# A change to a kernel

A Trainium2 kernel in raw Bass. Each change is traced through the code before it is run; then its result is given, and at the end why.

## The inputs

From the reference program:

~~~python
kernel_name = 'mk_conv_attn_hybrid_d2_conv_nchw128_r4_2dc75a'
~~~

The reference program's inputs, by name, type and shape:

~~~text
x: float32 [4, 32, 16, 16]
L0_conv_W_fc: float32 [32, 32]
L0_conv_b_fc: float32 [32]
L0_conv_gamma: float32 [32]
L0_conv_beta: float32 [32]
L1_ffn_sigma: float32 [16]
L1_ffn_phi: float32 [1024, 16]
L1_ffn_M_u: float32 [4, 3, 32, 32]
L1_ffn_M_phi_plus: float32 [4, 16, 32, 32]
L1_ffn_M_phi_minus: float32 [4, 16, 32, 32]
L1_ffn_log_weights: float32 [4]
L1_ffn_gumbel: float32 [4]
~~~

## The kernel

This version passes the check below. Lines that stand in the diff are not repeated here, as marked.

~~~python
from contextlib import ExitStack
import numpy as np
import concourse.bass as bass
from concourse import mybir
ALU = mybir.AluOpType
ACT = mybir.ActivationFunctionType
F32 = mybir.dt.float32
F16 = mybir.dt.float16
I32 = mybir.dt.int32
AX_X = mybir.AxisListType.X
RMAX = bass.bass_isa.ReduceOp.max
B, C, T = 4, 32, 256
P = B * C
HT = T // 2
NX = 4
K = 16
NTAU = 3
PH = P // C
T4 = T // PH
NPAIR = C // 2
BN_EPS = 1e-5
GN_EPS = 1e-5
LN_EPS = 1e-5
RADIUS2 = 16.0 ** 2
USCALE = 256.0
GTOP = 2.0 ** 13
# ... lines 27 to 41 stand in the diff
            return ctx.enter_context(nc.sbuf_tensor(name, shape, dt))
        sems = {}
        def sem(name):
            if name not in sems:
                sems[name] = ctx.enter_context(nc.semaphore("s_" + name))
            return sems[name]
        bank = [ctx.enter_context(nc.psum_tensor(f"bank{i}", [P, 512], F32)) for i in range(4)]
        quad = ctx.enter_context(nc.psum_tensor("quad", [P, 4, 512], F32))
        chainA, chainB, gbank = bank[0], bank[1], bank[2:4]
        x_sb = sb("x_sb", [P, T])
        cst = sb("cst", [P, NCONST])
        sml = sb("sml", [P, NSMALL])
        m_sb = sb("m_sb", [P, C * C])
# ... lines 55 to 71 stand in the diff
        st = sb("st", [P, 8])
        h = sb("h", [P, T])
        hsq = sb("hsq", [P, T])
        sqj = sb("sqj", [P, B, T])
        thr = sb("thr", [P, 2, B])
        hgraph = sb("hgraph", [P, B, 2, T])
        deg = sb("deg", [P, 2, B])
        rdeg = sb("rdeg", [P, 2, B])
        rdegb = sb("rdegb", [P, 2, B, C])
        rdegc = sb("rdegc", [P, T])
        xe = sb("xe", [P, 2, P])
        edgec = sb("edgec", [P, T])
        edget = sb("edget", [P, 2, B, C])
        conv = sb("conv", [P, T])
        bnst = sb("bnst", [P, B, 6])
        y = sb("y", [P, T])
        th = sb("th", [P, T])
        x1 = sb("x1", [P, T])
        xm = sb("xm", [P, T])
        sq = sb("sq", [P, T])
        std = sb("std", [P, 8])
        rstd = sb("rstd", [P, 8])
        rstdb = sb("rstdb", [P, 2, B, C])
# ... lines 95 to 106 stand in the diff
        lmax, lsum, smax, ws, sig, sc, isc, p2, wsel = (tiny[:, n:n + 1] for n in range(9))
        lrec, bnd, fmax = tiny[:, 9:10], tiny[:, 10:11], tiny[:, 11:12]
# ... lines 109 to 115 stand in the diff
        def spots(name):
            names = list(SPOTS)
            a = sum(SPOTS[n] for n in names[:names.index(name)])
            return range(a, a + SPOTS[name])
        assert sum(SPOTS.values()) == NPAIR
# ... lines 121 to 127 stand in the diff
            sp.dma_start(out, res[:, :]).then_inc(sem("out"), 16)
            sp.wait_ge(sem("out"), 16)
# ... lines 130 to 231 stand in the diff
                for q in spots(name):
                    if q == 0:
                        pe.wait_ge(sem("phis"), 1)
                        pe.wait_ge(sem("mbd_a"), PH)
                        pe.wait_ge(sem("mbd_v"), PH)
                    if q >= 2:
                        pe.wait_ge(sem("g_low"), q - 1)
                    for n in range(2):
                        mm = pe.matmul(gbank[q % 2][:, n * T:(n + 1) * T],
# ... lines 241 to 282 stand in the diff
                        pe.wait_ge(sem("compare"), 2 * b + 2)
# ... lines 284 to 302 stand in the diff
            g_psum("silu")
            pe.wait_ge(sem("x1"), 1)
            pe.matmul(quad[:, 0, 0:T], cst[:, CENTER_BD:CENTER_BD + P], x1[:, :], start=True, stop=True)\
              .then_inc(sem("xm_psum"), 1)
            g_psum("ln1")
            def variance(n_th):
                pe.wait_ge(sem("sq"), n_th)
                for n in range(2):
# ... lines 311 to 340 stand in the diff
                    r = slice(32 * b, 32 * b + 32)
                    mm = pe.matmul(quad[32 * j:32 * j + 32, b, 0:T4],
# ... lines 343 to 373 stand in the diff
            step = [0]
            def link(ins):
                step[0] += 1
                ins.then_inc(sem("dve_step"), 1)
                dve.wait_ge(sem("dve_step"), step[0])
# ... lines 379 to 480 stand in the diff
            link(dve.tensor_tensor(conv[:, :], conv[:, :], h[:, :], ALU.add))
# ... lines 482 to 488 stand in the diff
            link(dve.reciprocal(brstd, bstd))
# ... lines 490 to 548 stand in the diff
    same_group = group[:, None] == group[None, :]
    same_chan = chan[:, None] == chan[None, :]
    center = same_chan - 1.0 / C
    k = p % K
    minus = (p // K) % 2
    j = p // (2 * K)
    f = np.arange(T)
    tau = f[None, :] - j[:, None]
    sign = np.where((minus[:, None] == 1) & (tau % 2 == 1), -1.0, 1.0)
    c = np.zeros((P, NCONST))
    c[:, IDENT:IDENT + P] = np.eye(P)
    c[:, CENTER_BD:CENTER_BD + P] = center * same_group
    c[:, CENTER_ALL:CENTER_ALL + P] = center
    c[:, SAME_C:SAME_C + P] = same_chan
# ... lines 563 to 574 stand in the diff
    import concourse.bacc as bacc
    from concourse.bass_utils import run_bass_kernel_spmd
    as_np = np.asarray
    small = np.zeros((P, NSMALL), np.float32)
    for b in range(B):
        small[32 * b:32 * b + 32, P_WT + 32 * b:P_WT + 32 * b + 32] = as_np(L0_conv_W_fc).T
    small[:, P_BIAS:P_BIAS + P] = np.tile(as_np(L0_conv_b_fc), B)
    small[:, P_GAMMA] = np.tile(as_np(L0_conv_gamma), B)
    small[:, P_BETA] = np.tile(as_np(L0_conv_beta), B)
# ... lines 584 to 589 stand in the diff
    for j in range(PH):
        phi4[j, :, :, j:] = phi[:T - j].T
    mu = as_np(L1_ffn_M_u)
    mu4 = np.zeros((PH, C, NX, 2 * PH, C), np.float32)
    for j in range(PH):
        for tap in range(NTAU):
            mu4[j, :, :, j + tap, :] = mu[:, tap].transpose(1, 0, 2)
    ins = {
        "in_x": np.ascontiguousarray(as_np(x)).reshape(P, T),
        "in_consts": constants(),
        "in_small": small,
        "in_mfilt": np.ascontiguousarray(mfilt),
        "in_phi4": phi4.reshape(P, T),
        "in_mu4": mu4.reshape(P, NX * T),
    }
    nc = bacc.Bacc("TRN2", target_bir_lowering=False, num_devices=1)
    aps = [nc.dram_tensor(n, a.shape, mybir.dt.from_np(a.dtype), kind="ExternalInput").ap() for n, a in ins.items()]
    out = nc.dram_tensor("out", (P, T), F32, kind="ExternalOutput").ap()
    stu_hybrid_kernel(nc, *aps, out)
    r = run_bass_kernel_spmd(nc, [ins], core_ids=[0])
    return r.results[0]["out"].reshape(B, C, 16, 16)
~~~

## The check

Each version is built for the chip and then run in the instruction-level simulator with its race detector on. The run must end, and the outputs must be finite and agree with the reference within bounds. A version can fail by a data race, a semaphore race, a deadlock, NaN or inf, wrong values, a read of memory that it has not written, or a refusal by the build. The simulator fills memory that was never written with NaN and refuses most reads of bytes that still belong to an earlier tile. The race detector takes semaphore waits and drains, with what follows from them, as order. Queue order serves between TensorE's matmuls and transposes, except in the row-tile case below; on another engine it does not order a compute instruction's write after an earlier compute instruction's read, whatever the distance. It also counts as data races, when nothing orders them, two engines on one PSUM bank and 32-partition quadrant, reads included; two matmuls from different row tiles of one tiling mode into one bank and quadrant; and two Pool instructions in which different Q7 cores both read or both write the same 16 partitions, the cores being counted from each operand's start partition. A wait on an engine's compute instruction covers its earlier compute instructions. Most reads of SBUF or PSUM bytes last written under another tensor's name are refused, padding included.

## Change 1, to the kernel above

~~~diff
--- before.py
+++ after.py
@@ -27,15 +27,14 @@
 IDENT, CENTER_BD, CENTER_ALL, SAME_C, REP_K = (n * P for n in range(5))
 SIGN = 5 * P
 COL32 = SIGN + T
-COLHALF = COL32 + B
-EXPERT = COLHALF + B
-BMASK = EXPERT + NX
-TMASK = BMASK + B * 6
-FIRST = TMASK + NX * T
-NCONST = FIRST + NX
+BMASK = COL32 + B
+NCONST = BMASK + B * 6
 P_WT, P_BIAS, P_GAMMA, P_BETA, P_SIGMA, P_LOGW, P_GUMBEL = 0, P, 2 * P, 2 * P + 1, 2 * P + 2, 2 * P + 3, 2 * P + 7
-NSMALL = P_GUMBEL + NX
-SPOTS = dict(gram=0, compare=2, edge=2, vert=2, bn=2, silu=2, ln1=2, scores=2, av=2, ln2=0)
+P_EXPERT = P_GUMBEL + NX
+P_RANK = P_EXPERT + NX
+NSMALL = P_RANK + NX
+SPOTS = dict(silu=2, ln1=2, z=4, scores=4, av=4, ln2=0)
+WARM_START, WARM_LN2, WARM_VAR = 8, 2, 5
 def stu_hybrid_kernel(nc, x, consts, small, mfilt, phi4, mu4, out):
     with ExitStack() as ctx:
         def sb(name, shape, dt=F32):
@@ -55,17 +54,19 @@
         phi_sb = sb("phi_sb", [P, T])
         phis = sb("phis", [P, T])
         mu_sb = sb("mu_sb", [P, NX, T])
-        halfblk = sb("halfblk", [P, B, P])
+        halfblk = sb("halfblk", [P, B, P], F16)
+        hq = sb("hq", [P, 2, T], F16)
+        busy = sb("busy", [P, 512], F16)
+        spare = sb("spare", [P, 1])
+        cover = sb("cover", [P, NX])
+        maskp = sb("maskp", [P, B, T4])
         mbd = sb("mbd", [P, C, PH, C])
         eps = sb("eps", [P, 4])
         lg = sb("lg", [P, 8 * NX])
         tiny = sb("tiny", [P, 32])
         rw = sb("rw", [P, P])
-        arm = sb("arm", [P, T])
-        ars = sb("ars", [P, T])
         amax = sb("amax", [P, 4])
         gmax = sb("gmax", [P, 4])
-        maskc = sb("maskc", [P, T])
         gh = sb("gh", [P, T4, PH, C], F16)
         gl = sb("gl", [P, T4, PH, C], F16)
         g01 = sb("g01", [P, T])
@@ -95,12 +96,12 @@
         z = sb("z", [P, T])
         zt = sb("zt", [P, 2, B, C])
         e_sb = sb("e_sb", [P, B, 2, T])
-        den = sb("den", [P, B, 2])
+        den = sb("den", [P, 2, B])
         o_sb = sb("o_sb", [P, T])
         t2 = sb("t2", [P, T])
         u32 = sb("u32", [P, T])
         u2 = sb("u2", [P, 2, B, T4], F16)
-        yb = sb("yb", [P, T])
+        yb = sb("yb", [P, 2, B, T4])
         res = sb("res", [P, T])
         ident = cst[:, IDENT:IDENT + P]
         logits, expl, soft, onehot, wts = (lg[:, n * NX:(n + 1) * NX] for n in range(5))
@@ -109,7 +110,7 @@
         ltmp = lg[:, 5 * NX:6 * NX]
         mean, var, gstd, grstd = (st[:, n:n + 1] for n in range(4))
         bnaff = sb("bnaff", [P, 8])
-        bstd, brstd, ba, bb = (bnaff[:, n + 2:n + 3] for n in range(4))
+        bstd, brstd, ba, bb, ba2, bb2 = (bnaff[:, n + 2:n + 3] for n in range(6))
         rs6 = sb("rs6", [P, 6])
         cs6 = sb("cs6", [P, 6])
         block = ctx.enter_context(nc.Block())
@@ -121,7 +122,7 @@
         @block.sync
         def _(sp):
             sp.dma_start(x_sb[:, :], x).then_inc(sem("x_in"), 16)
-            sp.dma_start(sml[:, :], small).then_inc(sem("small_in"), 16)
+            sp.dma_start(cst[:, :], consts).then_inc(sem("const_in"), 16)
             sp.dma_start(phi_sb[:, :], phi4).then_inc(sem("phi_in"), 16)
             sp.dma_start(mu_sb[:, :, :], mu4.rearrange("p (i f) -> p i f", i=NX)).then_inc(sem("mu_in"), 16)
             sp.wait_ge(sem("res"), 1)
@@ -130,102 +131,113 @@
         @block.gpsimd
         def _(pool):
             pool.memset(halfblk[:, :, :], 0.0).then_inc(sem("zero"), 1)
-            pool.memset(mbd[:, :, :, :], 0.0).then_inc(sem("zero"), 1)
-            pool.wait_ge(sem("zero"), 2)
+            pool.wait_ge(sem("zero"), 1)
             for b in range(B):
                 pool.memset(halfblk[32 * b:32 * b + 32, b, :], 0.5).then_inc(sem("halfblk"), 1)
-            pool.wait_ge(sem("phi_in"), 16)
-            pool.wait_ge(sem("const_in"), 16)
-            pool.wait_ge(sem("halfblk"), B)
-            pool.tensor_tensor(phis[:, :], phi_sb[:, :], cst[:, SIGN:SIGN + T], ALU.mult).then_inc(sem("phis"), 1)
+            pool.memset(mbd[:, :, :, :], 0.0).then_inc(sem("zero"), 1)
+            pool.wait_ge(sem("mu_in"), 16)
+            pool.wait_ge(sem("wts"), 1)
+            pool.wait_ge(sem("zero"), 2)
+            for i in range(NX):
+                pool.tensor_scalar(mu_sb[:, i, :], mu_sb[:, i, :], wts[:, i:i + 1], 0.0, ALU.mult, ALU.add)\
+                    .then_inc(sem("muw"), 1)
+            for i in range(1, NX):
+                pool.wait_ge(sem("muw"), NX + i - 1)
+                pool.tensor_tensor(mu_sb[:, 0, :], mu_sb[:, 0, :], mu_sb[:, i, :], ALU.add).then_inc(sem("muw"), 1)
             pool.wait_ge(sem("amax"), 4)
             pool.partition_all_reduce(gmax[:, :], amax[:, :], P, RMAX).then_inc(sem("gmax"), 1)
+            pool.wait_ge(sem("scale"), 1)
+            pool.wait_ge(sem("gmax"), 1)
+            pool.tensor_scalar(mu_sb[:, 1, :], mu_sb[:, 0, :], sc, 0.0, ALU.mult, ALU.add).then_inc(sem("ars"), 1)
             pool.wait_ge(sem("ars"), 1)
             pool.wait_ge(sem("g_low"), NPAIR)
             ghv = gh[:, 0:2, :, :].rearrange("p m r e -> p (m r e)")
             glv = gl[:, 0:2, :, :].rearrange("p m r e -> p (m r e)")
             pool.tensor_tensor(g01[:, :], ghv, glv, ALU.add).then_inc(sem("g01"), 1)
             pool.wait_ge(sem("g01"), 1)
-            pool.tensor_tensor(g01[:, :], g01[:, :], ars[:, :], ALU.add).then_inc(sem("g01"), 1)
+            pool.tensor_tensor(g01[:, :], g01[:, :], mu_sb[:, 1, :], ALU.add).then_inc(sem("g01"), 1)
             pool.wait_ge(sem("g01"), 2)
-            pool.tensor_copy(ghv, g01[:, :]).then_inc(sem("g01"), 1)
+            pool.tensor_scalar(ghv, g01[:, :], 1.0, 0.0, ALU.mult, ALU.add).then_inc(sem("g01"), 1)
             pool.wait_ge(sem("g01"), 3)
             pool.tensor_tensor(glv, g01[:, :], ghv, ALU.subtract).then_inc(sem("g_ready"), 1)
         @block.scalar
         def _(act):
-            act.dma_start(cst[:, :], consts).then_inc(sem("const_in"), 16)
+            act.dma_start(sml[:, :], small).then_inc(sem("small_in"), 16)
             act.dma_start(m_sb[:, :], mfilt).then_inc(sem("m_in"), 16)
+            def tables(func):
+                act.activation(spare[:, :], eps[:, 0:1], func)
             def g_high(name):
                 for q in spots(name):
                     act.wait_ge(sem("g_psum"), q + 1)
-                    act.wait_ge(sem("scale"), 1)
                     act.activation(gh[:, :, :, 2 * q:2 * q + 2].rearrange("p m r e -> p e (m r)"),
-                                   gbank[q % 2][:, :].rearrange("p (e f) -> p e f", e=2), ACT.Copy, scale=sc)\
+                                   gbank[q % 2][:, :].rearrange("p (e f) -> p e f", e=2), ACT.Copy)\
                        .then_inc(sem("g_high"), 1)
             act.wait_ge(sem("eps"), 1)
+            tables(ACT.Sqrt)
             act.wait_ge(sem("gn_mv"), 1)
             act.activation(gstd, var, ACT.Sqrt, bias=eps[:, 0:1]).then_inc(sem("gn_std"), 1)
             act.wait_ge(sem("small_in"), 16)
             act.activation(sig, sml[:, P_SIGMA:P_SIGMA + 1], ACT.Sqrt).then_inc(sem("sig"), 1)
             act.wait_ge(sem("sig"), 1)
             act.activation(sig, sig, ACT.Sqrt).then_inc(sem("sig"), 1)
+            act.wait_ge(sem("h"), 1)
+            act.activation(hq[:, 0, :], h[:, :], ACT.Square).then_inc(sem("hsq_high"), 1)
             act.wait_ge(sem("logits"), 1)
             act.activation(expl, ltmp, ACT.Exp).then_inc(sem("expl"), 1)
-            act.wait_ge(sem("h"), 1)
-            act.activation(hsq[:, :], h[:, :], ACT.Square).then_inc(sem("hsq"), 1)
             for n, bk in enumerate((chainA, chainB)):
                 act.wait_ge(sem("sqj_psum"), n + 1)
                 act.activation(sqj[:, 2 * n:2 * n + 2, :], bk[:, :].rearrange("p (b t) -> p b t", b=2), ACT.Copy)\
                    .then_inc(sem("sqj"), 1)
+            tables(ACT.Sqrt)
+            act.wait_ge(sem("rdeg"), 1)
+            act.activation(rdegb[:, :, :, :], rdeg[:, :, :].unsqueeze(3).broadcast_to([P, 2, B, C]), ACT.Copy)\
+               .then_inc(sem("rdegb"), 1)
+            act.wait_ge(sem("edge_psum"), 1)
+            act.activation(edgec[:, :], chainA[:, 0:T], ACT.Copy).then_inc(sem("edgec"), 1)
+            act.wait_ge(sem("rdegc_psum"), 1)
+            act.activation(rdegc[:, :], chainA[:, 0:T], ACT.Copy).then_inc(sem("rdegc"), 1)
             act.wait_ge(sem("zero"), 2)
             act.wait_ge(sem("mix_psum"), 2)
-            act.wait_ge(sem("amax"), 4)
+            act.wait_ge(sem("amax"), 2)
             for j in range(PH):
                 act.activation(mbd[32 * j:32 * j + 32, 16:32, j, :],
                                gbank[1][32 * j:32 * j + 32, :].rearrange("p (e d) -> p e d", d=C), ACT.Copy)\
                    .then_inc(sem("mbd_a"), 1)
-            g_high("gram")
-            g_high("compare")
-            g_high("edge")
-            act.wait_ge(sem("edge_psum"), 1)
-            act.activation(edgec[:, :], chainA[:, 0:T], ACT.Copy).then_inc(sem("edgec"), 1)
-            act.wait_ge(sem("rdeg"), 1)
-            act.activation(rdegb[:, :, :, :], rdeg[:, :, :].unsqueeze(3).broadcast_to([P, 2, B, C]), ACT.Copy)\
-               .then_inc(sem("rdegb"), 1)
-            act.wait_ge(sem("rdegc_psum"), 1)
-            act.activation(rdegc[:, :], chainA[:, 0:T], ACT.Copy).then_inc(sem("rdegc"), 1)
-            g_high("vert")
-            g_high("bn")
             act.wait_ge(sem("bn_mv"), 1)
             act.activation(bstd, bnaff[:, 1:2], ACT.Sqrt, bias=eps[:, 1:2]).then_inc(sem("bn_std"), 1)
+            tables(ACT.Exp)
+            act.wait_ge(sem("halves"), 1)
+            act.activation(th[:, :], conv[:, :], ACT.Tanh, scale=ba2, bias=bb2).then_inc(sem("th"), 1)
+            tables(ACT.Sqrt)
             g_high("silu")
-            act.wait_ge(sem("y"), 1)
-            act.activation(th[:, :], y[:, :], ACT.Tanh, scale=0.5).then_inc(sem("th"), 1)
-            g_high("ln1")
             act.wait_ge(sem("xm_psum"), 1)
             act.activation(sq[:, :], quad[:, 0, 0:T], ACT.Square).then_inc(sem("sq"), 1)
+            g_high("ln1")
             act.wait_ge(sem("var_psum"), 1)
             act.activation(std[:, :], chainB[:, 0:8], ACT.Sqrt, bias=eps[:, 2:3]).then_inc(sem("std"), 1)
-            g_high("scores")
+            tables(ACT.Exp)
+            g_high("z")
             act.wait_ge(sem("zt_psum"), 1)
             act.activation(zt[:, :, :, :].rearrange("p h b c -> p (h b c)"), chainB[:, 0:T], ACT.Copy)\
                .then_inc(sem("zt"), 1)
             for b in range(B):
-                act.wait_ge(sem("scores"), b + 1)
-                act.activation(e_sb[:, b, :, :].rearrange("p h t -> p (h t)"), quad[:, b, :], ACT.Exp)\
-                   .then_inc(sem("exp"), 1)
-            g_high("av")
+                for n in range(2):
+                    act.wait_ge(sem("scores"), 2 * b + n + 1)
+                    act.activation(e_sb[:, b, n, :], quad[:, b, n * T:(n + 1) * T], ACT.Exp,
+                                   accum_out=den[:, n, b:b + 1]).then_inc(sem("exp"), 1)
+                if b == 1:
+                    g_high("scores")
+            tables(ACT.Sqrt)
             act.wait_ge(sem("av"), 1)
             act.activation(o_sb[:, :], chainA[:, 0:T], ACT.Copy).then_inc(sem("o"), 1)
-            g_high("ln2")
+            g_high("av")
             act.wait_ge(sem("xm_psum"), 2)
             act.activation(sq[:, :].rearrange("p (b t) -> p b t", b=B), quad[:, :, 0:T4], ACT.Square)\
                .then_inc(sem("sq"), 1)
+            g_high("ln2")
             act.wait_ge(sem("var_psum"), 2)
             act.activation(std[:, :], chainB[:, 0:8], ACT.Sqrt, bias=eps[:, 3:4], scale=USCALE ** -2)\
                .then_inc(sem("std"), 1)
-            act.wait_ge(sem("u32"), 1)
-            act.activation(u2[:, 0, :, :].rearrange("p b t -> p (b t)"), u32[:, :], ACT.Copy).then_inc(sem("u_high"), 1)
         @block.tensor
         def _(pe):
             def g_psum(name):
@@ -241,42 +253,50 @@
                                        mbd[:, 2 * q + n, :, :].rearrange("p j d -> p (j d)"), phis[:, :],
                                        start=True, stop=True)
                     mm.then_inc(sem("g_psum"), 1)
+            def keep_busy(dst, count):
+                for _ in range(count):
+                    pe.matmul(dst, busy[:, 0:P], busy[:, :], start=True, stop=True)
             def turn(dst, src, signal):
                 for n in range(2):
                     mm = pe.transpose(dst[:, n * P:(n + 1) * P], src[:, n * P:(n + 1) * P], ident)
                 mm.then_inc(sem(signal), 1)
-            pe.wait_ge(sem("m_in"), 16)
-            pe.wait_ge(sem("rw"), 1)
-            for n in range(2):
+            def gram(b, src, signal):
+                r = slice(32 * b, 32 * b + 32)
+                for n in range(2):
+                    pe.matmul(quad[:, b, n * T:(n + 1) * T], src[r, n * HT:(n + 1) * HT], src[r, :],
+                              start=True, stop=True).then_inc(sem(signal), 1)
+            def mix(n):
                 pe.matmul(gbank[n][:, :], rw[:, :], m_sb[:, 512 * n:512 * n + 512], start=True, stop=True)\
                   .then_inc(sem("mix_psum"), 1)
-            pe.wait_ge(sem("hsq"), 1)
+            pe.wait_ge(sem("busy"), 1)
+            keep_busy(gbank[1][:, :], WARM_START)
+            pe.wait_ge(sem("h"), 1)
+            gram(0, h, "gram")
+            pe.wait_ge(sem("hsq_high"), 1)
+            pe.wait_ge(sem("hsq_low"), 1)
             pe.wait_ge(sem("halfblk"), B)
             for b in range(B):
-                mm = pe.matmul((chainA, chainB)[b // 2][:, (b % 2) * T:(b % 2) * T + T], halfblk[:, b, :], hsq[:, :],
-                               start=True, stop=True)
+                for part in range(2):
+                    mm = pe.matmul((chainA, chainB)[b // 2][:, (b % 2) * T:(b % 2) * T + T], halfblk[:, b, :],
+                                   hq[:, part, :], start=(part == 0), stop=(part == 1))
                 if b % 2:
                     mm.then_inc(sem("sqj_psum"), 1)
+                if b == 1:
+                    for n in range(2):
+                        for part in range(2):
+                            mm = pe.matmul(gbank[0][:, n * B:(n + 1) * B], hq[:, part, n * HT:(n + 1) * HT],
+                                           halfblk[:, :, 0], start=(part == 0), stop=(part == 1))
+                    mm.then_inc(sem("sqi_psum"), 1)
+            gram(1, h, "gram")
+            gram(2, h, "gram")
+            pe.wait_ge(sem("small_in"), 16)
             for n in range(2):
-                for b in range(B):
-                    r = slice(32 * b, 32 * b + 32)
-                    mm = pe.matmul(quad[:, b, n * T:(n + 1) * T], h[r, n * HT:(n + 1) * HT], h[r, :],
-                                   start=True, stop=True)
-                    mm.then_inc(sem("gram"), 1)
-            pe.wait_ge(sem("sqj"), 1)
-            for n in range(2):
-                mm = pe.matmul(chainA[:, n * B:(n + 1) * B], hsq[:, n * HT:(n + 1) * HT], cst[:, COLHALF:COLHALF + B],
-                               start=True, stop=True)
-            mm.then_inc(sem("sqi_psum"), 1)
-            pe.wait_ge(sem("sqj"), 2)
-            for n in range(2):
-                mm = pe.matmul(chainB[:, n * P:(n + 1) * P], h[:, n * HT:(n + 1) * HT], sml[:, P_WT:P_WT + P],
+                mm = pe.matmul(gbank[1][:, n * P:(n + 1) * P], h[:, n * HT:(n + 1) * HT], sml[:, P_WT:P_WT + P],
                                start=True, stop=True)
             mm.then_inc(sem("xe_psum"), 1)
-            g_psum("gram")
-            g_psum("compare")
+            gram(3, h, "gram")
             pe.wait_ge(sem("xe"), 1)
-            pe.wait_ge(sem("thr"), 1)
+            pe.wait_ge(sem("sqj"), 1)
             for b in range(B):
                 for n in range(2):
                     if n == 0:
@@ -284,19 +304,23 @@
                     mm = pe.matmul(chainA[32 * b:32 * b + 32, 0:T], xe[:, n, 32 * b:32 * b + 32], hgraph[:, b, n, :],
                                    start=(n == 0), stop=(n == 1))
             mm.then_inc(sem("edge_psum"), 1)
-            g_psum("edge")
+            pe.wait_ge(sem("m_in"), 16)
+            pe.wait_ge(sem("rw"), 1)
+            pe.wait_ge(sem("thr"), 1)
+            mix(0)
+            pe.wait_ge(sem("const_in"), 16)
             pe.wait_ge(sem("edgec"), 1)
+            pe.wait_ge(sem("sqj"), 2)
             turn(chainB, edgec, "edget_psum")
             pe.wait_ge(sem("rdegb"), 1)
             turn(chainA, rdegb[:, :, :, :].rearrange("p h b c -> p (h b c)"), "rdegc_psum")
-            g_psum("vert")
+            mix(1)
             pe.wait_ge(sem("edget"), 1)
             for n in range(2):
                 for b in range(B):
                     mm = pe.matmul(quad[32 * b:32 * b + 32, 0, 0:T], edget[:, n, b, :], hgraph[:, b, n, :],
                                    start=(n == 0), stop=(n == 1))
             mm.then_inc(sem("vert_psum"), 1)
-            g_psum("bn")
             pe.wait_ge(sem("bnst"), 1)
             pe.matmul(chainB[:, 0:B * 6], cst[:, SAME_C:SAME_C + P], bnst[:, :, :].rearrange("p b s -> p (b s)"),
                       start=True, stop=True).then_inc(sem("bn_psum"), 1)
@@ -311,30 +335,27 @@
                     mm = pe.matmul(chainB[:, n * B:(n + 1) * B], sq[:, n * P:(n + 1) * P], cst[:, COL32:COL32 + B],
                                    start=True, stop=True)
                 mm.then_inc(sem("var_psum"), 1)
-                pe.wait_ge(sem("rstdb"), n_th)
-                turn(chainA, rstdb[:, :, :, :].rearrange("p h b c -> p (h b c)"), "rstdc_psum")
             variance(1)
+            g_psum("z")
+            pe.wait_ge(sem("rstdb"), 1)
+            turn(chainA, rstdb[:, :, :, :].rearrange("p h b c -> p (h b c)"), "rstdc_psum")
+            pe.wait_ge(sem("z"), 1)
+            gram(0, z, "scores")
+            turn(chainB, z, "zt_psum")
+            gram(1, z, "scores")
             g_psum("scores")
-            pe.wait_ge(sem("z"), 1)
-            for b in range(B):
-                r = slice(32 * b, 32 * b + 32)
-                for n in range(2):
-                    mm = pe.matmul(quad[:, b, n * T:(n + 1) * T], z[r, n * HT:(n + 1) * HT], z[r, :],
-                                   start=True, stop=True)
-                mm.then_inc(sem("scores"), 1)
-                if b == 0:
-                    turn(chainB, z, "zt_psum")
-            g_psum("av")
+            gram(2, z, "scores")
+            gram(3, z, "scores")
             pe.wait_ge(sem("zt"), 1)
             for b in range(B):
-                pe.wait_ge(sem("exp"), b + 1)
+                pe.wait_ge(sem("exp"), 2 * b + 2)
                 for n in range(2):
                     mm = pe.matmul(chainA[32 * b:32 * b + 32, 0:T], zt[:, n, b, :], e_sb[:, b, n, :],
                                    start=(n == 0), stop=(n == 1))
             mm.then_inc(sem("av"), 1)
             pe.wait_ge(sem("rstdb"), 2)
             turn(chainB, rstdb[:, :, :, :].rearrange("p h b c -> p (h b c)"), "rden_psum")
-            g_psum("ln2")
+            g_psum("av")
             pe.wait_ge(sem("t2"), 1)
             for j in range(PH):
                 for b in range(B):
@@ -343,31 +364,36 @@
                                    cst[r, CENTER_ALL + 32 * j:CENTER_ALL + 32 * j + 32], t2[r, j:T:PH],
                                    start=True, stop=True)
             mm.then_inc(sem("xm_psum"), 1)
-            pe.wait_ge(sem("sq"), 2)
-            for n in range(2):
-                mm = pe.matmul(chainB[:, n * B:(n + 1) * B], sq[:, n * P:(n + 1) * P], cst[:, COL32:COL32 + B],
-                               start=True, stop=True)
-            mm.then_inc(sem("var_psum"), 1)
+            g_psum("ln2")
+            keep_busy(gbank[1][:, :], WARM_LN2)
+            variance(2)
+            keep_busy(gbank[1][:, :], WARM_VAR)
             pe.wait_ge(sem("rstdb"), 3)
             turn(chainA, rstdb[:, :, :, :].rearrange("p h b c -> p (h b c)"), "rstdc_psum")
+            pe.wait_ge(sem("xm"), 2)
+            for r in range(PH):
+                pe.matmul(quad[:, r, 0:T4], ident, t2[:, r:T:PH], start=True, stop=False, skip_group_check=True)
+            acc = gbank[0][:, :].rearrange("p (s b t) -> p s b t", s=2, b=B)
+            steps = [*range(2, T4), 0, 1]
+            pe.wait_ge(sem("g_low"), NPAIR)
             pe.wait_ge(sem("u_high"), 1)
+            for m in steps:
+                if m == 0:
+                    pe.wait_ge(sem("g_ready"), 1)
+                pe.matmul(acc[:, 0, :, m:T4], gl[:, m, :, :].rearrange("p r e -> p (r e)"), u2[:, 0, :, 0:T4 - m],
+                          start=(m == steps[0]), stop=False, skip_group_check=True)
             pe.wait_ge(sem("u_low"), 1)
-            pe.wait_ge(sem("g_ready"), 1)
-            acc = gbank[0][:, :].rearrange("p (s b t) -> p s b t", s=2, b=B)
-            for m in range(T4):
-                w = T4 - m
-                pe.matmul(acc[:, :, :, m:T4], gh[:, m, :, :].rearrange("p r e -> p (r e)"), u2[:, :, :, 0:w],
-                          start=(m == 0), stop=False, skip_group_check=True)
-                mm = pe.matmul(acc[:, 0, :, m:T4], gl[:, m, :, :].rearrange("p r e -> p (r e)"), u2[:, 0, :, 0:w],
-                               start=False, stop=(m == T4 - 1), skip_group_check=True)
+            for m in steps:
+                mm = pe.matmul(acc[:, :, :, m:T4], gh[:, m, :, :].rearrange("p r e -> p (r e)"),
+                               u2[:, :, :, 0:T4 - m], start=False, stop=(m == steps[-1]), skip_group_check=True)
             mm.then_inc(sem("stu_psum"), 1)
-            pe.wait_ge(sem("stu"), 1)
-            yv = yb[:, :].rearrange("p (b t) -> p b t", b=B)
+            pe.wait_ge(sem("stu"), 2)
             for b in range(B):
                 for r in range(PH):
                     q = slice(32 * r, 32 * r + 32)
-                    mm = pe.matmul(quad[32 * b:32 * b + 32, r, 0:T4], cst[q, IDENT + 32 * r:IDENT + 32 * r + 32],
-                                   yv[q, b, :], start=True, stop=True)
+                    for part in range(2):
+                        mm = pe.matmul(quad[32 * b:32 * b + 32, r, 0:T4], cst[q, IDENT + 32 * r:IDENT + 32 * r + 32],
+                                       yb[q, part, b, :], start=False, stop=(part == 1), skip_group_check=True)
             mm.then_inc(sem("back"), 1)
         @block.vector
         def _(dve):
@@ -379,102 +405,80 @@
             def g_low(name):
                 for q in spots(name):
                     dve.wait_ge(sem("g_high"), q + 1)
-                    dve.scalar_tensor_tensor(out=gl[:, :, :, 2 * q:2 * q + 2].rearrange("p m r e -> p (m r) e"),
-                                             in0=gbank[q % 2][:, :].rearrange("p (e f) -> p f e", e=2), scalar=sc,
-                                             in1=gh[:, :, :, 2 * q:2 * q + 2].rearrange("p m r e -> p (m r) e"),
-                                             op0=ALU.mult, op1=ALU.subtract).then_inc(sem("g_low"), 1)
+                    dve.tensor_tensor(gl[:, :, :, 2 * q:2 * q + 2].rearrange("p m r e -> p e (m r)"),
+                                      gbank[q % 2][:, :].rearrange("p (e f) -> p e f", e=2),
+                                      gh[:, :, :, 2 * q:2 * q + 2].rearrange("p m r e -> p e (m r)"),
+                                      ALU.subtract).then_inc(sem("g_low"), 1)
             for n, v in enumerate((GN_EPS, BN_EPS, LN_EPS, LN_EPS * USCALE ** -2)):
                 ins = dve.memset(eps[:, n:n + 1], v)
             ins.then_inc(sem("eps"), 1)
+            dve.memset(busy[:, :], 1.0).then_inc(sem("busy"), 1)
             dve.wait_ge(sem("x_in"), 16)
             link(dve.bn_stats(rs6[:, :], x_sb[:, :]))
             dve.bn_aggr(st[:, 0:2], rs6[:, :]).then_inc(sem("gn_mv"), 1)
             dve.wait_ge(sem("gn_std"), 1)
             link(dve.reciprocal(grstd, gstd))
             dve.tensor_scalar(h[:, :], x_sb[:, :], mean, grstd, ALU.subtract, ALU.mult).then_inc(sem("h"), 1)
+            dve.wait_ge(sem("h"), 1)
+            dve.tensor_tensor(hsq[:, :], h[:, :], h[:, :], ALU.mult).then_inc(sem("hsq"), 1)
             dve.wait_ge(sem("small_in"), 16)
             link(dve.tensor_tensor(logits, sml[:, P_LOGW:P_LOGW + NX], sml[:, P_GUMBEL:P_GUMBEL + NX], ALU.add))
             link(dve.reduce_max(lmax, logits, AX_X))
             dve.tensor_scalar(ltmp, logits, lmax, None, ALU.subtract).then_inc(sem("logits"), 1)
+            dve.wait_ge(sem("hsq"), 1)
+            dve.wait_ge(sem("hsq_high"), 1)
+            dve.tensor_tensor(hq[:, 1, :], hsq[:, :], hq[:, 0, :], ALU.subtract).then_inc(sem("hsq_low"), 1)
             dve.wait_ge(sem("expl"), 1)
             link(dve.reduce_sum(lsum, expl, AX_X))
             link(dve.reciprocal(lrec, lsum))
             link(dve.tensor_scalar(soft, expl, lrec, None, ALU.mult))
             link(dve.reduce_max(smax, soft, AX_X))
-            dve.wait_ge(sem("const_in"), 16)
-            link(dve.scalar_tensor_tensor(out=ltmp, in0=soft, scalar=smax, in1=cst[:, FIRST:FIRST + NX],
+            link(dve.scalar_tensor_tensor(out=ltmp, in0=soft, scalar=smax, in1=sml[:, P_RANK:P_RANK + NX],
                                           op0=ALU.is_equal, op1=ALU.mult))
             link(dve.reduce_max(fmax, ltmp, AX_X))
             link(dve.tensor_scalar(onehot, ltmp, fmax, None, ALU.is_equal))
+            dve.wait_ge(sem("sqi_psum"), 1)
+            dve.tensor_scalar(thr[:, :, :].rearrange("p h b -> p (h b)"), gbank[0][:, 0:2 * B], -1.0, RADIUS2 / 2,
+                              ALU.mult, ALU.add).then_inc(sem("thr"), 1)
             link(dve.tensor_tensor(wts, onehot, soft, ALU.subtract))
-            link(dve.tensor_tensor(wts, wts, soft, ALU.add))
-            link(dve.tensor_tensor_reduce(ltmp, wts, cst[:, EXPERT:EXPERT + NX], 1.0, 0.0, ALU.mult, ALU.add, wsel))
-            dve.wait_ge(sem("sig"), 2)
-            link(dve.tensor_tensor(ws, wsel, sig, ALU.mult))
-            dve.tensor_scalar(rw[:, :], cst[:, REP_K:REP_K + P], ws, None, ALU.mult).then_inc(sem("rw"), 1)
-            dve.wait_ge(sem("mu_in"), 16)
-            link(dve.tensor_scalar(arm[:, :], mu_sb[:, 0, :], wts[:, 0:1], None, ALU.mult))
-            for i in range(1, NX):
-                link(dve.scalar_tensor_tensor(out=arm[:, :], in0=mu_sb[:, i, :], scalar=wts[:, i:i + 1], in1=arm[:, :],
-                                              op0=ALU.mult, op1=ALU.add))
-            dve.tensor_reduce(amax[:, 0:1], arm[:, :], AX_X, ALU.max, apply_absolute_value=True).then_inc(sem("amax"), 1)
-            dve.wait_ge(sem("phi_in"), 16)
-            dve.tensor_reduce(amax[:, 1:2], phi_sb[:, :], AX_X, ALU.max, apply_absolute_value=True)\
-               .then_inc(sem("amax"), 1)
-            for n in range(2):
-                dve.wait_ge(sem("mix_psum"), n + 1)
-                dve.tensor_reduce(amax[:, 2 + n:3 + n], gbank[n][:, :], AX_X, ALU.max, apply_absolute_value=True)\
-                   .then_inc(sem("amax"), 1)
-            dve.wait_ge(sem("zero"), 2)
-            for j in range(PH):
-                dve.tensor_copy(mbd[32 * j:32 * j + 32, 0:16, j, :],
-                                gbank[0][32 * j:32 * j + 32, :].rearrange("p (e d) -> p e d", d=C))\
-                   .then_inc(sem("mbd_v"), 1)
-            dve.wait_ge(sem("gmax"), 1)
-            link(dve.tensor_tensor(bnd, gmax[:, 2:3], gmax[:, 3:4], ALU.max))
-            link(dve.scalar_tensor_tensor(out=bnd, in0=bnd, scalar=2.0 * K, in1=gmax[:, 1:2],
-                                          op0=ALU.mult, op1=ALU.mult))
-            link(dve.tensor_scalar(bnd, bnd, gmax[:, 0:1], 1e-30, ALU.add, ALU.max))
-            link(dve.tensor_scalar(p2.bitcast(I32), bnd.bitcast(I32), 0x7F800000, None, ALU.bitwise_and))
-            link(dve.reciprocal(isc, p2))
-            link(dve.tensor_scalar(sc, isc, GTOP / 2, None, ALU.mult))
-            dve.tensor_scalar(isc, p2, 2.0 / GTOP / USCALE, None, ALU.mult).then_inc(sem("scale"), 1)
-            dve.tensor_scalar(ars[:, :], arm[:, :], sc, None, ALU.mult).then_inc(sem("ars"), 1)
-            tm = cst[:, TMASK:TMASK + NX * T].rearrange("p (i t) -> p i t", i=NX)
-            link(dve.tensor_scalar(maskc[:, :], tm[:, 0, :], onehot[:, 0:1], None, ALU.mult))
-            for i in range(1, NX):
-                link(dve.scalar_tensor_tensor(out=maskc[:, :], in0=tm[:, i, :], scalar=onehot[:, i:i + 1],
-                                              in1=maskc[:, :], op0=ALU.mult, op1=ALU.add))
-            dve.wait_ge(sem("scale"), 1)
-            link(dve.tensor_scalar(maskc[:, :], maskc[:, :], isc, None, ALU.mult))
-            dve.wait_ge(sem("sqi_psum"), 1)
-            dve.tensor_scalar(thr[:, :, :].rearrange("p h b -> p (h b)"), chainA[:, 0:2 * B], -1.0, RADIUS2 / 2,
-                              ALU.mult, ALU.add).then_inc(sem("thr"), 1)
-            dve.wait_ge(sem("xe_psum"), 1)
-            dve.tensor_tensor(xe[:, :, :], chainB[:, 0:2 * P].rearrange("p (h f) -> p h f", h=2),
-                              sml[:, P_BIAS:P_BIAS + P].unsqueeze(1).broadcast_to([P, 2, P]), ALU.add)\
-               .then_inc(sem("xe"), 1)
-            g_low("gram")
-            dve.wait_ge(sem("sqj"), 2)
+            dve.tensor_tensor(wts, wts, soft, ALU.add).then_inc(sem("wts"), 1)
+            def weigh():
+                dve.wait_ge(sem("wts"), 1)
+                link(dve.tensor_tensor(ltmp, wts, sml[:, P_EXPERT:P_EXPERT + NX], ALU.mult))
+                link(dve.reduce_sum(wsel, ltmp, AX_X))
+                dve.wait_ge(sem("sig"), 2)
+                link(dve.tensor_tensor(ws, wsel, sig, ALU.mult))
+                dve.wait_ge(sem("const_in"), 16)
+                dve.tensor_scalar(rw[:, :], cst[:, REP_K:REP_K + P], ws, None, ALU.mult).then_inc(sem("rw"), 1)
             dve.wait_ge(sem("thr"), 1)
-            dve.wait_ge(sem("gram"), 2 * B)
             for b in range(B):
+                dve.wait_ge(sem("sqj"), b // 2 + 1)
                 for n in range(2):
+                    dve.wait_ge(sem("gram"), 2 * b + n + 1)
                     ins = dve.scalar_tensor_tensor(out=hgraph[:, b, n, :], in0=quad[:, b, n * T:(n + 1) * T],
                                                    scalar=thr[:, n, b:b + 1], in1=sqj[:, b, :],
                                                    op0=ALU.add, op1=ALU.is_gt, accum_out=deg[:, n, b:b + 1])
                     ins.then_inc(sem("compare"), 1)
+                if b == 2:
+                    dve.wait_ge(sem("xe_psum"), 1)
+                    dve.tensor_tensor(xe[:, :, :], gbank[1][:, 0:2 * P].rearrange("p (h f) -> p h f", h=2),
+                                      sml[:, P_BIAS:P_BIAS + P].unsqueeze(1).broadcast_to([P, 2, P]), ALU.add)\
+                       .then_inc(sem("xe"), 1)
             dve.wait_ge(sem("compare"), 2 * B)
             link(dve.tensor_scalar(deg[:, :, :], deg[:, :, :], 1.0, None, ALU.max))
             dve.reciprocal(rdeg[:, :, :], deg[:, :, :]).then_inc(sem("rdeg"), 1)
-            g_low("compare")
-            g_low("edge")
+            weigh()
+            dve.wait_ge(sem("phi_in"), 16)
+            dve.tensor_reduce(amax[:, 0:1], phi_sb[:, :], AX_X, ALU.max, apply_absolute_value=True)\
+               .then_inc(sem("amax"), 1)
             dve.wait_ge(sem("rdeg"), 1)
             dve.wait_ge(sem("edget_psum"), 1)
             dve.tensor_tensor(edget[:, :, :, :], chainB[:, 0:T].rearrange("p (h b c) -> p h b c", h=2, b=B),
                               rdeg[:, :, :].unsqueeze(3).broadcast_to([P, 2, B, C]), ALU.mult)\
                .then_inc(sem("edget"), 1)
-            g_low("vert")
+            dve.wait_ge(sem("mix_psum"), 2)
+            dve.tensor_reduce(amax[:, 1:2], gbank[1][:, :], AX_X, ALU.max, apply_absolute_value=True)\
+               .then_inc(sem("amax"), 1)
             dve.wait_ge(sem("vert_psum"), 1)
             dve.wait_ge(sem("rdegc"), 1)
             link(dve.tensor_tensor(conv[:, :], quad[:, 0, 0:T], rdegc[:, :], ALU.mult))
@@ -482,7 +486,6 @@
             link(dve.bn_stats(cs6[:, :], conv[:, :]))
             dve.tensor_tensor(bnst[:, :, :], cst[:, BMASK:BMASK + B * 6].rearrange("p (b s) -> p b s", b=B),
                               cs6[:, :].unsqueeze(1).broadcast_to([P, B, 6]), ALU.mult).then_inc(sem("bnst"), 1)
-            g_low("bn")
             dve.wait_ge(sem("bn_psum"), 1)
             dve.bn_aggr(bnaff[:, 0:2], chainB[:, 0:B * 6]).then_inc(sem("bn_mv"), 1)
             dve.wait_ge(sem("bn_std"), 1)
@@ -490,59 +493,87 @@
             link(dve.tensor_tensor(ba, brstd, sml[:, P_GAMMA:P_GAMMA + 1], ALU.mult))
             link(dve.scalar_tensor_tensor(out=bb, in0=ba, scalar=bnaff[:, 0:1], in1=sml[:, P_BETA:P_BETA + 1],
                                           op0=ALU.mult, op1=ALU.subtract))
+            dve.tensor_scalar(ba2, ba, 0.5, None, ALU.mult)
+            dve.tensor_scalar(bb2, bb, -0.5, None, ALU.mult).then_inc(sem("halves"), 1)
             dve.tensor_scalar(y[:, :], conv[:, :], ba, bb, ALU.mult, ALU.subtract).then_inc(sem("y"), 1)
-            g_low("silu")
             dve.wait_ge(sem("y"), 1)
             dve.wait_ge(sem("th"), 1)
             link(dve.scalar_tensor_tensor(out=th[:, :], in0=th[:, :], scalar=1.0, in1=y[:, :],
                                           op0=ALU.add, op1=ALU.mult))
             dve.scalar_tensor_tensor(out=x1[:, :], in0=th[:, :], scalar=0.5, in1=x_sb[:, :],
                                      op0=ALU.mult, op1=ALU.add).then_inc(sem("x1"), 1)
-            g_low("ln1")
-            def spread(n_th):
-                dve.wait_ge(sem("std"), n_th)
-                link(dve.reciprocal(rstd[:, :], std[:, :]))
+            dve.tensor_reduce(amax[:, 2:3], gbank[0][:, :], AX_X, ALU.max, apply_absolute_value=True)\
+               .then_inc(sem("amax"), 1)
+            dve.wait_ge(sem("muw"), 2 * NX - 1)
+            dve.tensor_reduce(amax[:, 3:4], mu_sb[:, 0, :], AX_X, ALU.max, apply_absolute_value=True)\
+               .then_inc(sem("amax"), 1)
+            dve.wait_ge(sem("zero"), 2)
+            for j in range(PH):
+                dve.tensor_copy(mbd[32 * j:32 * j + 32, 0:16, j, :],
+                                gbank[0][32 * j:32 * j + 32, :].rearrange("p (e d) -> p e d", d=C))\
+                   .then_inc(sem("mbd_v"), 1)
+            dve.wait_ge(sem("gmax"), 1)
+            link(dve.tensor_tensor(bnd, gmax[:, 1:2], gmax[:, 2:3], ALU.max))
+            link(dve.scalar_tensor_tensor(out=bnd, in0=bnd, scalar=2.0 * K, in1=gmax[:, 0:1],
+                                          op0=ALU.mult, op1=ALU.mult))
+            link(dve.tensor_scalar(bnd, bnd, gmax[:, 3:4], 1e-30, ALU.add, ALU.max))
+            link(dve.tensor_scalar(p2.bitcast(I32), bnd.bitcast(I32), 0x7F800000, None, ALU.bitwise_and))
+            link(dve.reciprocal(sc, p2))
+            link(dve.tensor_scalar(sc, sc, GTOP / 2, None, ALU.mult))
+            dve.tensor_scalar(isc, p2, 2.0 / GTOP / USCALE, None, ALU.mult).then_inc(sem("scale"), 1)
+            dve.scalar_tensor_tensor(out=phis[:, :], in0=phi_sb[:, :], scalar=sc, in1=cst[:, SIGN:SIGN + T],
+                                     op0=ALU.mult, op1=ALU.mult).then_inc(sem("phis"), 1)
+            g_low("silu")
+            def spread(src, n_th):
+                link(dve.reciprocal(rstd[:, :], src))
                 dve.tensor_copy(rstdb[:, :, :, :],
                                 rstd[:, :].rearrange("p (h b) -> p h b", h=2).unsqueeze(3).broadcast_to([P, 2, B, C]))\
                    .then_inc(sem("rstdb"), 1)
             dve.wait_ge(sem("sq"), 1)
             dve.tensor_copy(xm[:, :], quad[:, 0, 0:T]).then_inc(sem("xm"), 1)
-            spread(1)
+            g_low("ln1")
+            dve.wait_ge(sem("std"), 1)
+            spread(std[:, :], 1)
+            g_low("z")
             dve.wait_ge(sem("xm"), 1)
             dve.wait_ge(sem("rstdc_psum"), 1)
             dve.tensor_tensor(z[:, :], xm[:, :], chainA[:, 0:T], ALU.mult).then_inc(sem("z"), 1)
+            link(dve.tensor_scalar(cover[:, 0:NX], onehot, isc, None, ALU.mult))
+            for i in range(1, NX):
+                link(dve.tensor_tensor(cover[:, i:i + 1], cover[:, i:i + 1], cover[:, i - 1:i], ALU.add))
+            dve.memset(maskp[:, :, :], 1.0).then_inc(sem("mask"), 1)
+            dve.wait_ge(sem("mask"), 1)
+            for i in range(NX):
+                lo = 0 if i == NX - 1 else T4 >> (i + 1)
+                seg = maskp[:, :, lo:T4 >> i]
+                dve.tensor_scalar(seg, seg, cover[:, i:i + 1], None, ALU.mult).then_inc(sem("mask"), 1)
             g_low("scores")
-            for b in range(B):
-                dve.wait_ge(sem("exp"), b + 1)
-                dve.reduce_sum(den[:, b, :], e_sb[:, b, :, :], AX_X).then_inc(sem("den"), 1)
-            dve.wait_ge(sem("den"), B)
-            link(dve.reciprocal(rstd[:, :].rearrange("p (b h) -> p b h", b=B), den[:, :, :]))
-            dve.tensor_copy(rstdb[:, :, :, :],
-                            rstd[:, :].rearrange("p (b h) -> p h b", b=B).unsqueeze(3).broadcast_to([P, 2, B, C]))\
-               .then_inc(sem("rstdb"), 1)
+            dve.wait_ge(sem("exp"), 2 * B)
+            spread(den[:, :, :].rearrange("p h b -> p (h b)"), 2)
             g_low("av")
             dve.wait_ge(sem("o"), 1)
             dve.wait_ge(sem("rden_psum"), 1)
             link(dve.tensor_tensor(t2[:, :], chainB[:, 0:T], o_sb[:, :], ALU.mult))
             dve.tensor_tensor(t2[:, :], t2[:, :], x1[:, :], ALU.add).then_inc(sem("t2"), 1)
-            g_low("ln2")
             dve.wait_ge(sem("sq"), 2)
             dve.tensor_copy(xm[:, :].rearrange("p (b t) -> p b t", b=B), quad[:, :, 0:T4]).then_inc(sem("xm"), 1)
-            spread(2)
+            g_low("ln2")
+            dve.wait_ge(sem("std"), 2)
+            spread(std[:, :], 3)
             dve.wait_ge(sem("xm"), 2)
             dve.wait_ge(sem("rstdc_psum"), 2)
-            dve.tensor_tensor(u32[:, :], xm[:, :], chainA[:, 0:T], ALU.mult).then_inc(sem("u32"), 1)
-            dve.wait_ge(sem("u32"), 1)
-            dve.wait_ge(sem("u_high"), 1)
-            dve.tensor_tensor(u2[:, 1, :, :].rearrange("p b t -> p (b t)"), u32[:, :],
-                              u2[:, 0, :, :].rearrange("p b t -> p (b t)"), ALU.subtract).then_inc(sem("u_low"), 1)
+            uh, ul = (u2[:, n, :, :].rearrange("p b t -> p (b t)") for n in range(2))
+            dve.tensor_tensor(uh, xm[:, :], chainA[:, 0:T], ALU.mult).then_inc(sem("u_high"), 1)
+            link(dve.tensor_tensor(u32[:, :], xm[:, :], chainA[:, 0:T], ALU.mult))
+            dve.tensor_tensor(ul, u32[:, :], uh, ALU.subtract).then_inc(sem("u_low"), 1)
+            dve.wait_ge(sem("mask"), NX + 1)
             dve.wait_ge(sem("stu_psum"), 1)
-            link(dve.tensor_copy(yb[:, :], gbank[0][:, T:2 * T]))
-            dve.tensor_tensor(yb[:, :], gbank[0][:, 0:T], yb[:, :], ALU.add).then_inc(sem("stu"), 1)
+            for part in range(2):
+                dve.tensor_tensor(yb[:, part, :, :],
+                                  gbank[0][:, part * T:(part + 1) * T].rearrange("p (b t) -> p b t", b=B),
+                                  maskp[:, :, :], ALU.mult).then_inc(sem("stu"), 1)
             dve.wait_ge(sem("back"), 1)
-            rv = res[:, :].rearrange("p (t r) -> p r t", r=PH)
-            link(dve.tensor_tensor(rv, quad[:, :, 0:T4], maskc[:, :].rearrange("p (t r) -> p r t", r=PH), ALU.mult))
-            dve.tensor_tensor(res[:, :], res[:, :], t2[:, :], ALU.add).then_inc(sem("res"), 1)
+            dve.tensor_copy(res[:, :].rearrange("p (t r) -> p r t", r=PH), quad[:, :, 0:T4]).then_inc(sem("res"), 1)
 def constants():
     p = np.arange(P)
     group, chan = p // C, p % C
@@ -563,12 +594,7 @@
     c[:, REP_K:REP_K + P] = (k[:, None] == k[None, :]) & (minus[:, None] == minus[None, :])
     c[:, SIGN:SIGN + T] = sign
     c[:, COL32:COL32 + B] = (group[:, None] == np.arange(B)) / C
-    c[:, COLHALF:COLHALF + B] = (group[:, None] == np.arange(B)) / 2
-    c[:, EXPERT:EXPERT + NX] = group[:, None] == np.arange(NX)
     c[:, BMASK:BMASK + B * 6] = np.repeat(group[:, None] == np.arange(B), 6, axis=1)
-    for i in range(NX):
-        c[:, TMASK + i * T:TMASK + (i + 1) * T] = f < T >> i
-    c[:, FIRST:FIRST + NX] = np.arange(NX, 0, -1)
     return c.astype(np.float32)
 def kernel(x, L0_conv_W_fc, L0_conv_b_fc, L0_conv_gamma, L0_conv_beta, L1_ffn_sigma, L1_ffn_phi, L1_ffn_M_u,
            L1_ffn_M_phi_plus, L1_ffn_M_phi_minus, L1_ffn_log_weights, L1_ffn_gumbel):
@@ -584,6 +610,8 @@
     small[:, P_SIGMA] = np.tile(as_np(L1_ffn_sigma), P // K)
     small[:, P_LOGW:P_LOGW + NX] = as_np(L1_ffn_log_weights)
     small[:, P_GUMBEL:P_GUMBEL + NX] = as_np(L1_ffn_gumbel)
+    small[:, P_EXPERT:P_EXPERT + NX] = np.repeat(np.eye(NX), P // NX, axis=0)
+    small[:, P_RANK:P_RANK + NX] = np.arange(NX, 0, -1)
     mfilt = np.stack([as_np(L1_ffn_M_phi_plus), as_np(L1_ffn_M_phi_minus)], 1).transpose(0, 1, 2, 4, 3).reshape(P, C * C)
     phi = as_np(L1_ffn_phi)
     phi4 = np.zeros((PH, 2, K, T), np.float32)
~~~

### Trace

1. Hunks in order.
- Constants: `COLHALF`, `EXPERT`, `TMASK`, `FIRST` leave `cst`; `P_EXPERT`, `P_RANK` join `sml`; `SPOTS` = silu 2, ln1 2, z 4, scores 4, av 4, ln2 0 (sum 16 = `NPAIR`).
- Buffers: `halfblk` becomes F16; new `hq`, `busy`, `spare`, `cover`, `maskp`, `ba2`, `bb2`; `den` and `yb` reshaped; `arm`, `ars`, `maskc` gone.
- Sync and scalar queues swap the `cst` and `sml` loads.
- Pool: weighted sum in place in `mu_sb` (`muw`), then `ars`.
- Scalar: `tables()` writes `spare`; `hsq_high`; reordered copies; Exp with `accum_out=den`; Tanh from `conv`.
- Tensor: `keep_busy` into `gbank[1]`; `gram`, `mix`; sqi into `gbank[0]`, xe into `gbank[1]`; identity seed into `quad`; new STU order.
- Vector: `hsq_low`, `weigh`, `halves`, `phis`, `cover`/`maskp`, `uh` written on VectorE.
- Host: two new blocks in `small`.

2. `spare` on ScalarE. `tables` issues `act.activation(spare[:, :], eps[:, 0:1], func)` with no increment. It runs six times. Are the repeated writes ordered?
- First write, then `gn_std`, `sig`. `act.wait_ge(sem("sig"), 1)` waits on a later ScalarE instruction, which covers the first write.
- Second write (after the `sqj` copies) to third (`tables(ACT.Exp)` after `bstd`): the wait `bn_mv` follows from `bn_psum`, `bnst`, and `dve.wait_ge(sem("rdegc"), 1)`; `rdegc` is a ScalarE instruction after the second write. Ordered.
- Third write to fourth: between them stand `act.wait_ge(sem("halves"), 1)` and the Tanh. `halves` follows `dve.wait_ge(sem("bn_std"), 1)`, and `bstd` is issued before the third write. No wait lies between Tanh and `tables(ACT.Sqrt)`. So two ScalarE writes of the same 4 bytes per partition have only queue order.
- The check names queue order as sufficient only between TensorE instructions, and spells out only write-after-read for other engines. Write-after-write on one queue is not stated either way. Open, possible race.

3. `rdegb` and `deg`. ScalarE reads `rdeg` after `rdeg` 1; VectorE waits `compare` 8 before rewriting `deg`. Ordered.

4. First PSUM phase. `keep_busy(gbank[1])` waits `busy` 1. Row-tile question: `gram(0)` uses 32-row operands into `quad[:, 0]`, `gram(1..3)` go to banks 1, 2, 3: one row tile per bank. The sqi matmuls write `gbank[0][:, 0:8]`; n=0 opens and closes its group before n=1's `start=True`, so clearing bits costs nothing. `halfblk[:, :, 0]` is 0.5 on group b, equal to the old `COLHALF`. Both operands are F16. `thr` reads `gbank[0]` after `sqi_psum`; `mix(0)` waits `thr` 1. `mix(1)` overwrites `gbank[1]` after `pe.wait_ge(sem("xe"), 1)`. Closed by those waits.

5. Deadlock test in that phase. VectorE compare b waits `gram` 2b+n+1 and `sqj`; TensorE issues gram 1–6, `xe_psum`, gram 7–8 without needing VectorE beyond `h`, `hsq_low`. `xe` comes after b=2. `rw` comes from `weigh()` after `rdeg`; TensorE waits for it after `edge_psum`. `edget` precedes VectorE's `mix_psum` 2 wait; `mix(1)` is issued before `pe.wait_ge(sem("edget"), 1)`. No cycle here.

6. `chainA`: ScalarE copies `edgec`, then `rdegc` after `rdegc_psum`; the turn follows `edgec` 1. The edge matmuls wait `sqj` 1, and `turn(chainB)` waits `sqj` 2. Ordered.

7. `amax` counts, all from VectorE: 1 phi, 2 `gbank[1]`, 3 `gbank[0]`, 4 `mu_sb`. ScalarE reads `gbank[1]` after `amax` 2, so the two engines do not share the bank. VectorE's `gbank[0]` read follows its earlier `mix_psum` 2 wait. Pool waits 4. `muw` ends at 4+3 = 7 = `2 * NX - 1`. The Pool overwrite of `mu_sb[:, 1, :]` follows `gmax`, after `muw` 7.

8. The silu stage for a cycle. TensorE order: `bn_psum`, `g_psum("silu")`, then `pe.wait_ge(sem("x1"), 1)`. q=0 waits `phis`, `mbd_a`, `mbd_v`. VectorE produces `x1`, then `amax` 3, 4, `mbd_v`, waits `gmax`, then `phis`; none needs TensorE past `bn_psum`. ScalarE: `th`, `g_high("silu")`, `sq`, `g_high("ln1")`. TensorE: `xm_psum`, `g_psum("ln1")` q=2 waits `g_low` 1, given by `g_low("silu")`. VectorE waits `sq` 1, then `g_low("ln1")`. In z: TensorE q=4..7 wait `g_low` 3..6 before `rstdb` 1; VectorE does `spread(1)` before `g_low("z")`. In scores: ScalarE runs `g_high("scores")` after b=1 (needs `scores` 4, issued before `g_psum("scores")`); VectorE's `g_low("scores")` precedes `exp` 8. In av: `g_low("av")` follows spread 2; ScalarE `o` first, `av` already issued. All resolve.

9. `ba2`/`bb2`. `bb` is written by the `link` at its line, so reads are ordered. `ba2` is written without increment, covered by `halves`. Values: y = conv·ba − bb; Tanh input conv·ba/2 − bb/2. Correct. `th` rewritten after `th` 1.

10. `ltmp` reuse. ScalarE reads it before `expl` 1; VectorE writes after. In `weigh`, `ltmp` is written after the linked `onehot` read. `wts` second write follows a link. `thr` instruction sits unlinked but the next link covers it.

11. `rstd`/`rstdb` reuse. Spread 2 writes `rstd` after spread 1's copy read it: `rstdc_psum` 1 follows `rstdb` 1. Spread 3 follows `rden_psum`, after `rstdb` 2. Closed.

12. `maskp`. `cover[i]` = isc·Σ onehot[0..i]. Segments: i=0 [32,64), 1 [16,32), 2 [8,16), 3 [0,8). Expert e keeps t4 < 64>>e, that is segments i ≥ e. Matches. `cover` links precede. `mask` ends at 5 = `NX + 1`.

13. Final stage. `keep_busy(gbank[1], WARM_LN2)` writes `gbank[1]`; q=15 used it and VectorE read it in `g_low("av")`. TensorE waited `t2` 1, which VectorE issues after `g_low("av")`; `g_low` 16 followed `g_high` 16. Ordered. The `chainB` variance write follows `t2` through `sq` 2.

14. Identity seed into `quad[:, r, 0:T4]`: ScalarE's read is covered by `sq` 2, VectorE's by `xm` 2. `start=True` sets the bits for the 64 columns in all quadrants; the back matmuls add. From the back matmuls, each bank r gets row tile r only. Seed layout: partition (b,c), bank r, t4, as the rearranged `res` expects.

15. STU accumulate. First matmul m=2 has `start=True`, clearing the bank's bits; it writes s=0 columns t ≥ 2. Columns t=0,1 and the s=1 half are overwritten on first touch, since bits are clear: m=0 covers t=0,1 first, m=1 adds. For s=1, m=2 overwrites t ≥ 2, m=0 overwrites t=0,1. The Trainium skill (PSUM — Partial Sum Buffer) states overwrite where the bit is clear, element by element. m=0 then mixes add and overwrite in one matmul, which that rule allows. `gh[:, 0:2]` reads follow `g_ready`. Pool touches only m=0,1.

16. `uh` written, `u32` linked, which covers `uh` before `ul` reads it. `den` is written by `accum_out`, read after `exp` 8.

17. Weighing. No deadlock, value fault or unwritten read was found. The one unordered pair is step 2: third and fourth writes to `spare` with no wait covering the third. It exists on every schedule; whether it counts depends on the detector's treatment of same-engine write-after-write, and the check grants queue order only to TensorE. Forecast: a data race on `spare`, with a pass the main alternative.

Verdict before the run: it fails with a data race (chance of passing: 42 in 100).

### Result

The version failed with a data race.

~~~text
RaceCondition: Serialization hazard (Pool instruction with Q7 core 0 writing SBUF partitions 32-47 then Pool instruction with Q7 core 2 writing SBUF partitions 32-47): the earlier instruction is Pool instruction #7 and engine Pool is only synchronized with Pool instructions through #5 when the current instruction issues; two Q7 cores both reading, or both writing, the same 16 SBUF partitions at the same time can corrupt data and hang the Pool engine (seen on trn2 hardware). Make the Pool engine wait for the earlier instruction's completion before it issues the current one.
Earlier instruction:
I-64 :  PL Memset out=[dt.float16@halfblk_set+16512:[[512, 32], [1, 128]]] mode=Const constant=14336  update:S[s_halfblk]++1
Current instruction:
I-67 :  PL Memset out=[dt.float32@mbd_set:[[4096, 128], [1, 4096]]] mode=Const constant=0  update:S[s_zero]++1
~~~

## Trying a fix

Pool #7, I-64, is the `halfblk` memset for b=1 (offset 16512 = 32*512 + 128): Q7 core 0 writes partitions 32-47. I-67 clears `mbd` from partition 0, so core 2 writes them. The wait for `zero` 1 covers only #5; b=2 and b=3 stand equally open. The change moved the `mbd` memset behind the four block memsets without a wait. Waiting there for `halfblk` B covers all four and keeps the new order. A related unordered use of shared hardware stands in the PSUM handoffs: `gram` and `scores` are awaited at `2 * b + n + 1`, so at n=0 VectorE (b from 1) or ScalarE may read bank b while TensorE writes its other half. Both must wait for `2 * b + 2`.

~~~diff
--- before.py
+++ after.py
@@ -135,4 +135,5 @@
             for b in range(B):
                 pool.memset(halfblk[32 * b:32 * b + 32, b, :], 0.5).then_inc(sem("halfblk"), 1)
+            pool.wait_ge(sem("halfblk"), B)
             pool.memset(mbd[:, :, :, :], 0.0).then_inc(sem("zero"), 1)
             pool.wait_ge(sem("mu_in"), 16)
@@ -223,5 +224,5 @@
             for b in range(B):
                 for n in range(2):
-                    act.wait_ge(sem("scores"), 2 * b + n + 1)
+                    act.wait_ge(sem("scores"), 2 * b + 2)
                     act.activation(e_sb[:, b, n, :], quad[:, b, n * T:(n + 1) * T], ACT.Exp,
                                    accum_out=den[:, n, b:b + 1]).then_inc(sem("exp"), 1)
@@ -455,5 +456,5 @@
                 dve.wait_ge(sem("sqj"), b // 2 + 1)
                 for n in range(2):
-                    dve.wait_ge(sem("gram"), 2 * b + n + 1)
+                    dve.wait_ge(sem("gram"), 2 * b + 2)
                     ins = dve.scalar_tensor_tensor(out=hgraph[:, b, n, :], in0=quad[:, b, n * T:(n + 1) * T],
                                                    scalar=thr[:, n, b:b + 1], in1=sqj[:, b, :],
~~~

The four `halfblk` increments need nothing further, so the Pool wait ends and orders every block memset before the `mbd` one. TensorE issues both halves of each `gram` without waiting for their readers, so 2b+2 is reached and no cycle arises; the final counts stay at 8. The main remaining risk is the uncovered pair of ScalarE writes to `spare`, which the Pool message may have hidden. Values do not change, so a pass is more likely than not. Chance of passing: 72 in 100.

The patched version failed with a data race.

~~~text
RaceCondition: Single-core race (core 0)
WRITE(spare) without proper synchronization with prior op WRITE(spare) which is Activation instruction #20, but this WRITE is only synchronized with Activation instructions through #19.
Prior Instruction I-132 : ACT Activation out=[dt.float32@spare_set:[[1, 128], [1, 1]]] in=[dt.float32@eps_set:[[4, 128], [1, 1]], 0, 1, 0] func=ActivationFunctionType.Exp 
Current Instruction I-135 : ACT Activation out=[dt.float32@spare_set:[[1, 128], [1, 1]]] in=[dt.float32@eps_set:[[4, 128], [1, 1]], 0, 1, 0] func=ActivationFunctionType.Sqrt 
~~~

### A second try, on top of the first

The Pool fault is gone; the first patch held there, and another race that it hid now shows, the one weighed in step 2 of the trace. ScalarE #20, I-132, is `tables(ACT.Exp)` after `bstd`; I-135 is the `tables(ACT.Sqrt)` after the Tanh. Both write the one column of `spare`. The wait for `halves` follows `bn_std`, thus only #19, the `bstd` activation, and the Tanh between them is not awaited on ScalarE before I-135. The repair needs a wait that covers #20. `th` counts the Tanh, issued after #20, so waiting for `th` 1 covers it. The other repeats are ordered: by `sig`, by `rdegc` through `bn_mv`, by `g_high` 1 through `g_low` 1 and `g_psum` 3, and by `g_high` 5 through `g_low` 5 and `g_psum` 7.

~~~diff
--- before.py
+++ after.py
@@ -210,4 +210,5 @@
             act.wait_ge(sem("halves"), 1)
             act.activation(th[:, :], conv[:, :], ACT.Tanh, scale=ba2, bias=bb2).then_inc(sem("th"), 1)
+            act.wait_ge(sem("th"), 1)
             tables(ACT.Sqrt)
             g_high("silu")
~~~

The awaited Tanh was issued just before and depends on nothing later, so no deadlock arises. `th` has a single increment, so its count stays 1 for VectorE too. The wait covers #20 before `spare` is written again. Other reused buffers, `rstd`, `rstdb`, `xm`, `sq` and `ltmp`, recount as ordered. A further race or a value error after this point could still be hidden, but none was found. Chance of passing: 84 in 100.

The patched version passed the check.

The run shows no further fault in the patched version, in which both reported races are ordered and the `gram` and `scores` waits are raised; the patched version was not run on a chip. Both are cured: the `th` wait adds real order, holding ScalarE's next `tables` call until the Tanh completes. A column of `spare` per call would also do. The `gram` and `scores` waits give up overlap within a bank and were not tested alone. "Both must wait" is false for b=0: `sqj` and `zt_psum` already cover it.

## Why change 1 failed

The rule comes from the message and the check: cores count from the operand's start partition, and different cores may not write the same 16 partitions unordered. In the kernel before the change the `mbd` memset came first, covered by `zero` 2, and `pool.wait_ge(sem("halfblk"), B)` followed the quadrant memsets; that wait left with the `phis` block. The message reports corruption and hangs on trn2. The Trainium skill (GPSIMD Engine Reference) agrees that consecutive Pool instructions are no barrier between cores.

The second run gives another rule: the detector takes two ScalarE writes of the same bytes as a race unless a wait or an explicit drain covers the first. Before the change there was no `spare`.

The trace in hindsight. The forecast named a real race but not the one reported first. Steps 2 and 17 decided it on the third and fourth writes to `spare`. The first message names two Pool memsets; the second run reports exactly those two writes to `spare`, and so settles step 2's doubt on same-engine write-after-write for ScalarE. Step 1 omits the moved `mbd` memset and the lost `halfblk` wait, and no step applies the check's rule on Q7 cores.

Step 17 is false in "The one unordered pair is step 2": the Pool memsets are unordered too. So, for b = 1 to 3, is VectorE's read of `quad[:, b, 0:T]` after `gram` 2b+1 against TensorE's n=1 write into that bank; for b = 0 the wait on `sqj` 1 covers that write. The same holds for ScalarE's Exp after `scores` 2b+1 for b = 1 to 3, with `zt_psum` covering b = 0. Steps 5 and 8 tested those waits only for deadlock. No run reported these bank pairs, and the patched version closes them without a test of their own.

To carry over. When Pool instructions are reordered or a Pool block is removed with its waits, look at each pair of Pool instructions, adjacent or not, whose operands start at different partitions, even on different tensors. Where different Q7 cores then both read or both write the same 16 partitions, a wait or an explicit drain must cover the earlier instruction before the later one issues. A scratch tile that nobody reads also needs a wait or an explicit drain that covers the first of two ScalarE writes of the same bytes before the second.
